# A change to a kernel

A Trainium2 kernel in raw Bass. Each change is traced through the code before it is run; then its result is given, and at the end why.

## The inputs

From the reference program:

~~~python
kernel_name = 'mk_recurrent_d2_jaxref_r4_2cc86b'
~~~

The reference program's inputs, by name, type and shape:

~~~text
L0_attn_hidden: float32 [8, 512, 256]
L0_attn_W_in: float32 [1024, 256]
L0_attn_conv_w: float32 [512, 1, 4]
L0_attn_conv_b: float32 [512]
L0_attn_Wx: float32 [96, 512]
L0_attn_Wdt: float32 [512, 64]
L0_attn_bdt: float32 [512]
L0_attn_A_log: float32 [512, 16]
L0_attn_D: float32 [512]
L0_attn_conv_w_b: float32 [512, 1, 4]
L0_attn_conv_b_b: float32 [512]
L0_attn_Wx_b: float32 [96, 512]
L0_attn_Wdt_b: float32 [512, 64]
L0_attn_bdt_b: float32 [512]
L0_attn_A_b_log: float32 [512, 16]
L0_attn_D_b: float32 [512]
L0_attn_W_out: float32 [256, 512]
L0_ffn_Wr: float32 [8, 256]
L0_ffn_br: float32 [8]
L0_ffn_Wl1: float32 [8, 256, 1024]
L0_ffn_bl1: float32 [8, 1024]
L0_ffn_Wl2: float32 [8, 512, 256]
L0_ffn_bl2: float32 [8, 256]
L0_ffn_biases_N: float32 [8]
L1_attn_ln1_g: float32 [256]
L1_attn_ln1_b: float32 [256]
L1_attn_wq: float32 [256, 256]
L1_attn_wk: float32 [256, 256]
L1_attn_wv: float32 [256, 256]
L1_attn_wo: float32 [256, 256]
L1_attn_ln2_g: float32 [256]
L1_attn_ln2_b: float32 [256]
L1_attn_cms_w1: float32 [3, 256, 1024]
L1_attn_cms_b1: float32 [3, 1024]
L1_attn_cms_w2: float32 [3, 1024, 256]
L1_attn_cms_b2: float32 [3, 256]
L1_ffn_W: float32 [256, 256]
L1_ffn_b: float32 [256]
L1_ffn_V_r: float32 [256, 32]
L1_ffn_C: float32 [256, 32]
~~~

## The kernel

This version passes the check below. Parts that the changes do not touch are left out, as marked.

~~~python
import concourse.bass as bass
from concourse import mybir
from contextlib import ExitStack
P = 128
NB, L, DM = 8, 512, 256
DI, NS, R, KC = 512, 16, 64, 4
NE, HE = 8, 512
NH, HD = 16, 16
LV, HID = 3, 1024
RX = R + 2 * NS
RC = 32
NC = L // P
TC = NB * NC
KD = DM // P
# ... lines 15 to 20 stand in the diff
TPB = -(-(2 * TC + NE - 1) // (NB * RING)) * RING
T0 = (TPB + 1) // 2
NT = TPB * NB - T0
assert NT >= 2 * TC + NE - 1
CW = 0
CB = CW + 2 * DB * KC
BD = CB + 2 * DB
SD = BD + 2 * DB
AL = SD + 2 * DB
# ... lines 30 to 35 left out
class Chain:
    def __init__(self, eng, sem, base=0):
        self.eng, self.sem, self.base, self.n = eng, sem, base, 0
    def mark(self, ins):
        self.n += 1
        ins.then_inc(self.sem, 1)
    def link(self, ins):
        self.mark(ins)
        self.eng.wait_ge(self.sem, self.base + self.n)
def apart(eng, sem):
    eng.sem_inc(sem, 1)
def bass_mamba_moe_then_linear_attention_mlp(nc, x, w_inT, w_xT, w_dtT, w_outT, cols0, rows0, w_rT, wl1, bl1c, wl2, bl2,
# ... lines 48 to 56 left out
    xnT_dram = scratch("xnT_scratch", (NB, P, KD, L))
    xg_dram = scratch("xg_scratch", (NT * P, DM))
    yg_dram = scratch("yg_scratch", (NT * P, DM))
    b_dram = scratch("b_scratch", (2, 2 * NS, L))
# ... lines 61 to 64 left out
    with ctx:
        def sb(name, shape, dt=f32, where=ctx):
            return where.enter_context(nc.sbuf_tensor(name, shape, dt))
        def sem(name):
            return ctx.enter_context(nc.semaphore(name))
        def ps(name, shape, where):
            return where.enter_context(nc.psum_tensor(name, shape, f32))
        ident = sb("ident", [P, P])
        idle = sem("idle")
# ... lines 74 to 77 left out
        def part(at, n, inner):
            return held[:, at:at + n].rearrange("p (k m) -> p k m", m=inner)
# ... lines 80 to 89 left out
        wq_sem, cols1_in = sem("attention_first_weights_in"), sem("attention_cols_in")
        xs_in, head_read, cur_ready, y_in, moe_sum, moe_tanh = (
            sem(n) for n in ("xs_in", "head_read", "cur_ready", "y_in", "moe_sum", "moe_tanh"))
        chain1, var1, std1, n1_ready = (sem(n) for n in ("stage1_chain", "var1", "std1", "n1_ready"))
        HEAD = ("moe", "norm0", "norm1")
        HEAD_LINKS = 13
        def gather(pool, b):
# ... lines 97 to 99 left out
            for c in range(NC):
                for k, dst in enumerate((ya, yb)):
                    nc.gpsimd.indirect_dma_start(
                        out=dst[:, c, :], out_offset=None, in_=yg_dram,
                        in_offset=bass.IndirectOffsetOnAxis(cur[:, k, c:c + 1], 0)).then_inc(y_in, 16)
        def moe_chunk(a, c, ch):
            ch.link(nc.vector.tensor_scalar(xh[:, c, :], ya[:, c, :], share[:, 0, bass.ds(NC * a + c, 1)], None, ALU.mult))
            return nc.vector.scalar_tensor_tensor(out=xh[:, c, :], in0=yb[:, c, :], scalar=share[:, 1, bass.ds(NC * a + c, 1)],
                                                  in1=xh[:, c, :], op0=ALU.mult, op1=ALU.add)
        def moe_tail(dve, a, ch, th, s_in):
            dve.wait_ge(moe_tanh, a + 1)
            dve.wait_ge(xs_in, 32 * (a + 1))
            ch.link(nc.vector.scalar_tensor_tensor(out=xh[:, :, :], in0=th[:, :, :], scalar=1.0, in1=xh[:, :, :],
                                                   op0=ALU.add, op1=ALU.mult))
            ch.link(nc.vector.scalar_tensor_tensor(out=xh[:, :, :], in0=xh[:, :, :], scalar=0.5, in1=s_in[:, :, :],
                                                   op0=ALU.mult, op1=ALU.mult))
# ... lines 116 to 119 left out
        def norm_head(dve, src, ch):
            for c in range(NC):
                last = nc.vector.bn_stats(st1[:, c, :], src[:, c, :])
# ... lines 123 to 128 left out
        def norm_tail(dve, dst, src, a, nth, ch):
            dve.wait_ge(std1, 3 * a + nth + 1)
            ch.link(nc.vector.reciprocal(rs1[:, :], sd1[:, :]))
            for c in range(NC):
                last = nc.vector.tensor_scalar(dst[:, c, :], src[:, c, :], mv1[:, c, 0:1], rs1[:, c:c + 1],
                                               ALU.subtract, ALU.mult)
# ... lines 135 to 140 left out
        def later(number):
            return not (isinstance(number, int) and number == 0)
        lay0 = ExitStack()
        def s0(name, shape, dt=f32):
            return sb(name, shape, dt, lay0)
        w_in = s0("w_in", [P, KD, 2 * DI])
        w_x = s0("w_x", [P, 2, DB, P])
# ... lines 148 to 158 stand in the diff
        with layR:
            def sr(name, shape, dt=f32):
                return sb(name, shape, dt, layR)
            xaT = [sr(f"xaT{i}", [P, KD, L]) for i in range(2)]
            zero = sr("zero", [P, 2048])
            w_r = sr("w_r", [P, KD, NE])
            rows = sr("rows", [P, 2, NE])
# ... lines 166 to 179 left out
            own = sr("own", [P, NT, NE])
            ownf = sr("ownf", [P, NT, 1])
            posf = sr("posf", [P, TC, 1])
            wr_in = sem("routing_in")
            xa_in = [sem(f"xa_in{b}") for b in range(NB)]
            g0, gz, v0 = sem("routing_consts"), sem("zero_tile"), sem("routing_chain")
            var0, std0, xa_ready, aT_ps, aT_ready, aT_out = (sem(n) for n in ("var0", "std0", "xa_ready", "aT_ps", "aT_ready", "aT_out"))
            sc_ps, shift, exped, chosen, cnt_ps = (sem(n) for n in ("sc_ps", "shift", "exped", "chosen", "cnt_ps"))
            aT_outs = [sem("aT_out0"), sem("aT_out1")]
# ... lines 189 to 191 left out
            def _(sp):
# ... lines 193 to 198 left out
                flat = xg_dram.rearrange("(p r) d -> p (r d)", p=P)
                per = NT * DM // TPB
                for i in range(TPB):
                    if i < NB:
                        sp.wait_ge(aT_ready, KD * (i + 1))
                        sp.dma_start(xnT_dram[i], xaT[i % 2][:, :, :]).then_inc(aT_outs[i % 2], 16)
# ... lines 205 to 210 stand in the diff
                sp.dma_start(w_out[:, :, :], w_outT.rearrange("(k p) m -> p k m", p=P)).then_inc(w_sem, 16)
                for q in aT_outs:
                    sp.wait_ge(q, 16 * NB // 2)
                sp.wait_ge(zeroed, 16 * TPB)
            @blockR.gpsimd
            def _(pool):
# ... lines 217 to 224 left out
                step(nc.gpsimd.memset(ident[:, :], 0.0))
                step(nc.gpsimd.affine_select(out=ident[:, :], in_=ident[:, :], compare_op=ALU.not_equal, fill=1.0, base=0,
# ... lines 227 to 234 left out
            def _(act):
                for b in range(NB):
                    act.wait_ge(var0, b + 1)
                    nc.scalar.activation(sd[:, NC * b:NC * (b + 1)], rs[:, NC * b:NC * (b + 1)], ACT.Sqrt).then_inc(std0, 1)
                    for k in range(KD):
# ... lines 240 to 242 left out
                        nc.scalar.activation(xaT[b % 2][:, k, :], bankR[2 * (b % 2) + k][:, :], ACT.Copy).then_inc(aT_ready, 1)
                act.wait_ge(shift, 1)
                nc.scalar.activation(ex[:, :, :], ex[:, :, :], ACT.Exp).then_inc(exped, 1)
            @blockR.vector
            def _(dve):
# ... lines 248 to 250 left out
                for b in range(NB):
# ... lines 252 to 262 left out
                    for c in cs:
                        last = nc.vector.tensor_scalar(xa[:, c, :], xa[:, c, :], mv[:, c, 0:1], rs[:, c:c + 1],
                                                       ALU.subtract, ALU.mult)
# ... lines 266 to 275 left out
                nc.vector.tensor_tensor(ex[:, :, :], sc[:, :, :], red[:, :, :].broadcast_to(whole), ALU.subtract).then_inc(shift, 1)
# ... lines 277 to 289 left out
                for e in range(NE):
                    last = nc.vector.tensor_tensor_scan(cum[:, :, e], ones[:, 0:TC], tmp[:, :, e], 0.0, ALU.mult, ALU.add)
# ... lines 292 to 296 left out
                ch.link(nc.vector.tensor_tensor_scan(ends[:, :, 0], ones[:, 0:NE], ntl[:, :, 0], 0.0, ALU.mult, ALU.add))
                tt(base[:, :, :], ends[:, :, :], ntl[:, :, :], ALU.subtract)
                ch.link(nc.vector.tensor_scalar(base[:, :, :], base[:, :, :], float(P), None, ALU.mult))
# ... lines 300 to 302 left out
                for k, m in enumerate((m0, m1)):
                    tt(tmp[:, :, :], m[:, :, :], cum[:, :, :], ALU.mult)
# ... lines 305 to 309 left out
                tt(own[:, :, :], ends[:, :, 0].rearrange("p (c e) -> p c e", c=1).broadcast_to([P, NT, NE]),
                   iota_t[:, :].rearrange("p (t a) -> p t a", a=1).broadcast_to([P, NT, NE]), ALU.is_le)
                ch.link(nc.vector.reduce_sum(ownf[:, :, :], own[:, :, :], axis=AX))
# ... lines 313 to 316 left out
                tt(ex[:, :, :], ex[:, :, :], red[:, :, :].broadcast_to(whole), ALU.mult)
                tt(tmp[:, :, :], ex[:, :, :], ms[:, :, :], ALU.mult)
                ch.link(nc.vector.reduce_sum(red[:, :, :], tmp[:, :, :], axis=AX))
                ch.link(nc.vector.reciprocal(red[:, :, :], red[:, :, :]))
                tt(ex[:, :, :], ex[:, :, :], red[:, :, :].broadcast_to(whole), ALU.mult)
                for k, m in enumerate((m0, m1)):
                    tt(tmp[:, :, :], m[:, :, :], ex[:, :, :], ALU.mult)
                    ch.link(nc.vector.reduce_sum(share[:, k, :].rearrange("p (c a) -> p c a", a=1), tmp[:, :, :], axis=AX))
            @blockR.tensor
            def _(pe):
# ... lines 327 to 335 left out
                for b in range(NB):
                    pe.wait_ge(xa_ready, b + 1)
                    for k in range(KD):
                        for c in range(NC):
                            last = nc.tensor.transpose(bankR[2 * (b % 2) + k][:, c * P:(c + 1) * P],
                                                       xa[:, NC * b + c, k * P:(k + 1) * P], ident[:, :])
                        last.then_inc(aT_ps, 1)
                    pe.wait_ge(aT_ready, KD * (b + 1))
                    last = scores(b)
                last.then_inc(sc_ps, 1)
                pe.wait_ge(chosen, 1)
                flat = ms[:, :, :].rearrange("p c e -> p (c e)")
                nc.tensor.matmul(bankR[5][:, 0:TC * NE], before[:, :], flat, start=True, stop=True)
                nc.tensor.matmul(bankR[6][:, 0:TC * NE], ones[:, :], flat, start=True, stop=True).then_inc(cnt_ps, 1)
# ... lines 350 to 356 stand in the diff
            u = [s0(f"u{i}", [P, DB, L]) for i in range(2)]
# ... lines 358 to 364 stand in the diff
            so = s0("so", [P, NC, DM])
            w1 = [part(i * N_W1, N_W1, 2 * HE) for i in range(RING)]
            w2 = [part(RING * N_W1 + i * N_W2, N_W2, DM) for i in range(RING)]
            b1 = [s0(f"b1_{i}", [P, 2 * HB]) for i in range(RING)]
            b2 = [s0(f"b2_{i}", [1, DM]) for i in range(RING)]
            xg = [s0(f"xg{i}", [P, DM]) for i in range(RING)]
            yg = [s0(f"yg{i}", [P, DM]) for i in range(RING)]
            xgT = s0("xgT", [P, KD, P])
            sa = s0("sa", [P, HB, P])
            cb = s0("cb", [P, L])
            dA = [ps(f"dA{j}", [P, HF, L], lay0) for j in range(2)]
            hT = [ps(f"hT{i}", [P, DI], lay0) for i in range(2)]
# ... lines 377 to 383 stand in the diff
            dA_ready, dBu_ready, scan_done = sem("dA_ready"), sem("dBu_ready"), sem("scan_done")
            hT_ready, hT_used, yb_ps = sem("hT_ready"), sem("hT_used"), sem("yb_ps")
            cb_in, p_mul, p_add, skip_ready = sem("c_rows_in"), sem("pool_weighed"), sem("pool_added"), sem("skip_ready")
            y_ready, o_ps, so_ready, so_stored = (sem(n) for n in ("y_ready", "o_ps", "so_ready", "so_stored"))
            e_in = [sem(f"expert_in{i}") for i in range(RING)]
            y_st = [sem(f"yg_stored{i}") for i in range(RING)]
            xgT_ps, xgT_ready, a_ps, b_ps, sa_ready, hE_ready, l2_ps, yg_ready = (
                sem(n) for n in ("xgT_ps", "xgT_ready", "a_ps", "b_ps", "sa_ready", "hE_ready", "l2_ps", "yg_ready"))
# ... lines 392 to 396 left out
            PREP = [{s: [] for s in range(2 * NS)} for _ in range(2)]
            def plan(d, what, at):
                for k, s in enumerate(at):
                    PREP[d][s].append((what, k))
            plan(0, "proj", (0, 1, 6, 7))
# ... lines 402 to 409 left out
            plan(1, "silu", (8,))
            plan(1, "xd", (10,))
            plan(1, "dt", (11, 12, 13, 15))
            plan(1, "soft", (15,))
            plan(1, "c", (16,))
            OUT = {0: 0, 2: 1}
            SKIP = (0, 1, 4, 5)
# ... lines 417 to 422 stand in the diff
            def use_of(what, k, d, unit):
                return N_USE * unit + USES[d].index((what, k))
            def soft(eng, d, unit, quarter):
                h = slice(quarter % 2 * DB // 2, (quarter % 2 + 1) * DB // 2)
                if quarter < 2:
                    eng.wait_ge(sp_done, 2 * unit + quarter + 1)
                    eng.tensor_tensor(dt[d][:, h, :], dt[d][:, h, :], u[d][:, h, :], ALU.add).then_inc(dt_sum, 1)
                else:
                    eng.wait_ge(dt_sum, 2 * unit + 2)
                    eng.tensor_tensor(u[d][:, h, :], dt[d][:, h, :], xc[d][:, h, :], ALU.mult).then_inc(u_ready, 1)
            def tile_pieces(d, last):
                out = {s: [] for s in range(2 * NS)}
                every = 5 if last and d == 1 else 6
                for i in range(TPB - T0) if d == 1 else range(-T0, 0):
                    for at, piece in enumerate(("x", "a", "", "b", "gate", "down")):
                        out[every * (i % T0) + at].append((piece, i))
# ... lines 439 to 452 left out
            def _(sp):
# ... lines 454 to 461 left out
                def load_pair(d, p):
                    sp.dma_start(bb[p % 2][:, :, :], b_dram[d, 2 * p:2 * p + 2, :].partition_broadcast(P)).then_inc(bb_in[p % 2], 16)
                def load_c(d, m):
                    sp.dma_start(cb[:, :], b_dram[d, NS + m:NS + m + 1, :].partition_broadcast(P)).then_inc(cb_in, 16)
                def store_b(d, unit):
                    sp.wait_ge(p_used, use_of("xd", 0, d, unit) + 1)
# ... lines 468 to 477 stand in the diff
                load_c(0, POOLN[0])
                sp.wait_ge(dBu_ready, 2)
                load_pair(0, 2)
# ... lines 481 to 486 stand in the diff
                            if n == NS - 2 and unit_is_first(unit):
                                sp.wait_ge(grouped[0], 16 * 2 * EARLY)
                                sp.wait_ge(grouped[1], 16 * 2 * (TC - EARLY))
                                for i in range(RING):
                                    load_tile(i, i)
                            if n == 8 and more:
# ... lines 493 to 496 left out
                            for k, m in enumerate(POOLN):
                                if n == m + 2 and (k < NP - 1 or more):
# ... lines 499 to 507 left out
                            if n % 2 == 0:
                                p = n // 2 + 3
                                if p < NS // 2 or more:
# ... lines 511 to 518 left out
                for dst, src in ((wqkv_sb, wqkv), (wo_sb, wo)):
                    sp.dma_start(dst[:, :, :], src.rearrange("(k p) m -> p k m", p=P)).then_inc(wq_sem, 16)
# ... lines 521 to 526 left out
            def _(pool):
# ... lines 528 to 539 left out
                def weigh(d, unit, k):
# ... lines 541 to 543 left out
                    row = cb[:, :].rearrange("p (a l) -> p a l", a=1).broadcast_to([P, DB, L])
                    nc.gpsimd.tensor_tensor(hs[m % HS][:, :, :], hs[m % HS][:, :, :], row, ALU.mult).then_inc(p_mul, 1)
                def add(d, unit, b, k):
                    m = POOLN[k]
                    pool.wait_ge(p_mul, NP * unit + k + 1)
                    other = ysum
                    if k == 0 and d == 0:
                        other = xc[0]
# ... lines 552 to 556 left out
                    nc.gpsimd.tensor_tensor(ysum[:, :, :], other[:, :, :], hs[m % HS][:, :, :], ALU.add).then_inc(p_add, 1)
# ... lines 558 to 561 left out
                def state(d, unit, b, n):
# ... lines 563 to 572 left out
                    row = bb[n // 2 % 2][:, n % 2:n % 2 + 1, :].broadcast_to([P, DB, L])
                    nc.gpsimd.tensor_tensor(hs[n % HS][:, :, :], u[d][:, :, :], row, ALU.mult).then_inc(dBu_ready, 1)
                def body(b, last):
                    for d, unit, _, more in units(b, last):
                        for n in range(NS):
# ... lines 578 to 584 left out
                            if n >= NS - 3 and more:
# ... lines 586 to 592 left out
            def _(act):
                act.wait_ge(w_sem, 16 * N_W)
                a_cols = cols[:, AL:AL + 2 * DB * NS]
                nc.scalar.activation(a_cols, a_cols, ACT.Exp).then_inc(setup_a, 1)
                act.sem_inc(yg_ready, 1)
                act.wait_ge(hT_used, 2)
                def output(b, h, src):
                    act.wait_ge(o_ps, 2 * b + h + 1)
                    nc.scalar.activation(so[:, 2 * h:2 * h + 2, :], src[:, :].rearrange("p (c d) -> p c d", d=DM), ACT.Copy)\
                      .then_inc(so_ready, 1)
                def prepare(what, k, d, unit, b=0, first=False):
                    if what not in ("silu", "soft"):
                        use = use_of(what, k, d, unit)
# ... lines 606 to 612 stand in the diff
                        nc.scalar.activation(zs[:, k, :], src[:, :], ACT.Silu).then_inc(p_used, 1)
                    elif what == "conv":
                        if k == 0 and not (isinstance(unit, int) and unit < 2):
                            act.wait_ge(p_add, N_ADD * b + (NP if d == 0 else 0))
                        nc.scalar.activation(xc[d][:, k, :], src[:, :], ACT.Identity,
                                             bias=cols[:, CB + DB * d + k:CB + DB * d + k + 1]).then_inc(p_used, 1)
                    elif what == "silu":
                        act.wait_ge(p_used, use_of("conv", DB - 1, d, unit) + 1)
                        nc.scalar.activation(xc[d][:, :, :], xc[d][:, :, :], ACT.Silu).then_inc(xc_ready, 1)
                    elif what == "xd":
                        if not first:
                            act.wait_ge(b_stored, 16 * unit)
                        nc.scalar.activation(xdT[:, :], src[:, :], ACT.Copy).then_inc(p_used, 1)
                    elif what == "c":
                        turned_c = src[:, :].rearrange("p (c n) -> p c n", n=P)[:, :, R + NS:RX]
                        nc.scalar.activation(ct[d][:, :, :], turned_c, ACT.Copy)\
                          .then_inc(p_used, 1)
                    elif what == "dt":
                        if k == 0 and not (isinstance(unit, int) and unit < 2):
                            act.wait_ge(dBu_ready, NS * (unit - 1))
                        bias = cols[:, BD + DB * d + k:BD + DB * d + k + 1]
                        nc.scalar.activation(dt[d][:, k, :], src[:, :], ACT.Relu, bias=bias)
                        nc.scalar.activation(u[d][:, k, :], src[:, :], ACT.Abs, bias=bias).then_inc(p_used, 1)
                        act.wait_ge(p_used, use + 1)
                        nc.scalar.activation(u[d][:, k, :], u[d][:, k, :], ACT.Exp, scale=-1.0).then_inc(a_chain, 1)
                    elif what == "soft":
                        act.wait_ge(a_chain, DB * unit + DB)
                        for h in range(2):
                            half = u[d][:, HF * h:HF * (h + 1), :]
                            nc.scalar.activation(half, half, ACT.Ln, bias=1.0).then_inc(sp_done, 1)
                def decay(d, unit, n, j):
# ... lines 644 to 647 left out
                    for k in range(HF * j, HF * j + HF):
                        at = AL + (d * DB + k) * NS + n
                        if d == 0:
                            dst, src = dA[j][:, k % HF, 1:], dt[d][:, k, 1:]
                        else:
                            dst, src = dA[j][:, HF - 1 - k % HF, 1:], dt[d][:, k, :][:, ::-1][:, 1:]
                        last = nc.scalar.activation(dst, src, ACT.Exp, scale=cols[:, at:at + 1])
                    last.then_inc(dA_ready, 1)
                def skip(d, unit, k):
                    if k == 0:
                        act.wait_ge(u_ready, 2 * unit + 2)
                    at = SD + DB * d + k
                    nc.scalar.activation(xc[d][:, k, :], xc[d][:, k, :], ACT.Copy, scale=cols[:, at:at + 1]).then_inc(skip_ready, 1)
                def tile(piece, b, i):
                    t, r = TPB * b + i, i % RING
                    if piece == "x":
                        act.wait_ge(xgT_ps, t + 1)
                        nc.scalar.activation(xgT[:, :, :], moe[:, 0:DM].rearrange("p (k t) -> p k t", t=P), ACT.Copy)\
# ... lines 666 to 671 left out
                    elif piece == "down":
                        act.wait_ge(l2_ps, t + 1)
                        act.wait_ge(y_st[r], 16 * (TPB // RING * b + i // RING + 1))
                        nc.scalar.activation(yg[r][:, :], moe[:, 0:DM], ACT.Copy).then_inc(yg_ready, 1)
                def body(b, last):
                    for d, unit, tiles, more in units(b, last):
                        for n in range(NS):
                            for j in range(2):
# ... lines 680 to 682 left out
                                elif more:
                                    decay(1 - d, unit + 1, n + 3 - NS, j)
                                if more:
                                    for what, k in PREP[1 - d][s]:
                                        prepare(what, k, 1 - d, unit + 1, b)
# ... lines 688 to 695 left out
                for s in range(2 * NS):
                    for what, k in PREP[0][s]:
                        prepare(what, k, 0, 0, 0, True)
# ... lines 699 to 704 left out
                nc.scalar.activation(xm[:, :, :], xh[:, :, :], ACT.Tanh, scale=0.5).then_inc(moe_tanh, 1)
                act.wait_ge(so_stored, 16 * NB)
                for h, src in enumerate((prep, moe)):
                    output(NB - 1, h, src)
                    act.wait_ge(var1, h + 1)
                    nc.scalar.activation(sd1[:, :], rs1[:, :], ACT.Sqrt).then_inc(std1, 1)
            @block.vector
# ... lines 712 to 722 stand in the diff
                def scan(d, unit, n, j):
                    step = NS * unit + n
                    dve.wait_ge(dA_ready, 2 * step + j + 1)
                    if j == 0:
                        dve.wait_ge(dBu_ready, step + 1)
                    h = hs[n % HS][:, HF * j:HF * j + HF, :].rearrange("p k l -> p (k l)")
                    decay = dA[j][:, :, :].rearrange("p k l -> p (k l)")
                    if d == 1:
                        h = h[:, ::-1]
                    nc.vector.tensor_tensor_scan(h, decay, h, 0.0, ALU.mult, ALU.add).then_inc(scan_done, 1)
                def weigh(d, unit, n, c):
                    if n == 0 and c == 0:
                        dve.wait_ge(p_used, use_of("c", 0, d, unit) + 1)
                    dve.wait_ge(hT_ready, 4 * turned(unit, n) + c + 1)
                    if n == 0 and d == 0:
                        ins = nc.vector.tensor_scalar(yacc[:, c, :], hT[c % 2][:, :], ct[d][:, c, n:n + 1], None, ALU.mult)
                    else:
                        ins = nc.vector.scalar_tensor_tensor(out=yacc[:, c, :], in0=hT[c % 2][:, :], scalar=ct[d][:, c, n:n + 1],
                                                             in1=yacc[:, c, :], op0=ALU.mult, op1=ALU.add)
                    ins.then_inc(hT_used, 1)
                def gate(b, i):
# ... lines 744 to 746 left out
                    for m in range(HB):
                        last = nc.vector.scalar_tensor_tensor(out=sa[:, m, :], in0=moe[:, m * P:(m + 1) * P],
                                                              scalar=b1[r][:, HB + m:HB + m + 1], in1=sa[:, m, :],
                                                              op0=ALU.add, op1=ALU.mult)
                    last.then_inc(hE_ready, 1)
                def finish(b, k):
                    dve.wait_ge(yb_ps, DB * b + k + 1)
                    nc.vector.scalar_tensor_tensor(out=ysum[:, k, :], in0=hT[k % 2][:, :], scalar=0.5, in1=zs[:, k, :],
                                                   op0=ALU.mult, op1=ALU.mult).then_inc(y_ready, 1)
                def body(b, last):
                    for d, unit, tiles, more in units(b, last):
                        for n in range(NS):
                            for j in range(2):
                                if n + 2 < NS:
                                    scan(d, unit, n + 2, j)
                                elif more:
# ... lines 763 to 794 left out
            def _(pe):
                mm = nc.tensor.matmul
                pe.wait_ge(w_sem, 16 * N_W)
                pe.wait_ge(setup_g, 1)
                def prepare(what, k, d, unit, b, first=False):
                    if what in ("silu", "soft"):
                        return
                    use = use_of(what, k, d, unit)
                    if what == "proj" and k == 0:
                        pe.wait_ge(xnT_in, 16 * (b + 1))
                    dst = home(use, first)
                    if not first:
                        pe.wait_ge(p_used, use)
                    else:
                        source = {"conv": ("proj", k), "dt": ("xd", 0), "c": ("xd", 0)}
                        read = use_of(*source[what], d, unit) + 1 if what in source else 0
                        if max(read, use - 3) > 0:
                            pe.wait_ge(p_used, max(read, use - 3))
                    if use_of(what, k, d, 0) == 0 and d == 1 and later(b - 1):
                        pe.wait_ge(so_ready, 2 * (b - 1))
                    if what in ("proj", "gate"):
                        at = (d * DB + k) * P
                        for j in range(KD):
# ... lines 818 to 827 stand in the diff
                            last = mm(dst[:, :], w_x[:, d, j, :], xc[d][:, j, :], start=(j == 0), stop=(j == DB - 1))
                    elif what == "c":
                        for c in range(NC):
                            last = nc.tensor.transpose(dst[:, c * P:(c + 1) * P], xdT[:, c * P:(c + 1) * P], ident[:, :])
                    elif what == "dt":
                        last = mm(dst[:, :], w_dt[:, d, k * P:(k + 1) * P], xdT[:, :], start=True, stop=True)
                    last.then_inc(p_ps, 1)
                def output(h, dst):
                    for c in range(2 * h, 2 * h + 2):
                        for k in range(DB):
                            last = mm(dst[:, DM * (c % 2):DM * (c % 2 + 1)], ysum[:, k, c * P:(c + 1) * P],
                                      w_out[:, k, :], start=(k == 0), stop=(k == DB - 1))
                    last.then_inc(o_ps, 1)
                def turn(unit, n, c):
                    if c == 0:
                        pe.wait_ge(scan_done, 2 * (NS * unit + n) + 4)
                    pe.wait_ge(hT_used, 4 * turned(unit, n) + c + 1)
                    for k in range(DB):
                        last = nc.tensor.transpose(hT[c % 2][:, k * P:(k + 1) * P], hs[n % HS][:, k, c * P:(c + 1) * P], ident[:, :])
                    last.then_inc(hT_ready, 1)
                def tile(piece, b, i):
                    t, r = TPB * b + i, i % RING
                    if piece == "x":
                        pe.wait_ge(e_in[r], 80 * (TPB // RING * b + i // RING + 1))
                        pe.wait_ge(yg_ready, t + 1)
                        for k in range(KD):
                            last = nc.tensor.transpose(moe[:, k * P:(k + 1) * P], xg[r][:, k * P:(k + 1) * P], ident[:, :])
                        last.then_inc(xgT_ps, 1)
                    elif piece in ("a", "b"):
# ... lines 857 to 860 left out
                        at = 0 if piece == "a" else HB
                        for m in range(HB):
                            for k in range(KD):
                                last = mm(moe[:, m * P:(m + 1) * P], w1[r][:, k, (at + m) * P:(at + m + 1) * P], xgT[:, k, :],
                                          start=(k == 0), stop=(k == KD - 1))
                        last.then_inc(a_ps if piece == "a" else b_ps, 1)
                    elif piece == "down":
                        pe.wait_ge(hE_ready, t + 1)
                        for m in range(HB):
                            mm(moe[:, 0:DM], sa[:, m, :], w2[r][:, m, :], start=(m == 0), stop=False)
                        mm(moe[:, 0:DM], one_row[:, :], b2[r][:, :], start=False, stop=True).then_inc(l2_ps, 1)
                def body(b, last_batch):
                    for d, unit, tiles, more in units(b, last_batch):
                        for n in range(NS):
                            for j in range(2):
# ... lines 876 to 880 left out
                                if more:
                                    for what, k in PREP[1 - d][s]:
                                        prepare(what, k, 1 - d, unit + 1, b + 1)
                                for piece, i in tiles[s]:
                                    tile(piece, b, i)
                                if d == 0 and s in OUT and later(b):
                                    if OUT[s] == 0:
                                        pe.wait_ge(y_ready, DB * b)
                                        pe.wait_ge(p_used, N_USE * (unit + 1))
# ... lines 890 to 892 left out
                        if d == 1:
                            pe.wait_ge(hT_used, 4 * NW * (unit + 1) + 2)
                            pe.wait_ge(p_add, N_ADD * (b + 1))
                            for k in range(DB):
                                if k >= 2:
                                    pe.wait_ge(y_ready, DB * b + k - 1)
                                mm(hT[k % 2][:, :], ident[:, :], ysum[:, k, :], start=True, stop=False, skip_group_check=True)
                                for c in range(NC):
                                    last = mm(hT[k % 2][:, c * P:(c + 1) * P], yacc[:, c, k * P:(k + 1) * P], ident[:, :],
                                              start=False, stop=True, skip_group_check=True)
                                last.then_inc(yb_ps, 1)
                for s in range(2 * NS):
                    for what, k in PREP[0][s]:
                        prepare(what, k, 0, 0, 0, True)
                pe.wait_ge(p_used, N_USE)
                batches(pe, body)
                pe.wait_ge(y_ready, DB * NB)
                pe.wait_ge(p_used, 2 * NB * N_USE)
                pe.wait_ge(yg_ready, NT + 1)
                for h, dst in enumerate((prep, moe)):
                    output(h, dst)
        lay1 = ExitStack()
        with lay1:
# ... lines 916 to 930 left out
            xmT = s1("xmT", [P, KD, L])
            hT = s1("hT", [P, KD, L])
            qT = s1("qT", [P, KD, L])
            kT = [s1(f"kT{i}", [P, KD, L]) for i in range(2)]
# ... lines 935 to 939 left out
            yT = s1("yT", [P, KD, L])
            vT = s1("vT", [RC, DM])
            mT = [s1(f"mT{lv}", [P, KD, L]) for lv in range(LV)]
            gl = [s1(f"gl{i}", [P, L]) for i in range(2)]
# ... lines 944 to 946 left out
            wa_sem, wc_sem, set1_g = sem("attention_weights_in"), sem("cms_weights_in"), sem("set1_g")
            o_ready, o_stored, l_used, chain2 = (sem(n) for n in ("o_ready", "o_stored", "l_used", "stage2_chain"))
            bT_ps, bT_ready, qk_ps, q_ready, kv_ps, kv_ready = (sem(n) for n in ("bT_ps", "bT_ready", "qk_ps", "q_ready", "kv_ps", "kv_ready"))
            g_ps, g_sum, g_tanh = (sem(n) for n in ("g_ps", "g_sum", "g_tanh"))
            vT_ps, vT_ready, wf_ps, wf_ready = (sem(n) for n in ("vT_ps", "vT_ready", "wf_ps", "wf_ready"))
            s_ps, sm_ready, m_ps, m_ready, y_ps, vp_ready = (sem(n) for n in ("s_ps", "sm_ready", "m_ps", "m_ready", "y_ps", "vp_ready"))
            yT_ready, wo_ps, n2_ready = (sem(n) for n in ("yT_ready", "wo_ps", "n2_ready"))
            t2_ps, m_in, h_ps, gl_ready, l_ps, l_ready = (sem(n) for n in ("t2_ps", "m_in", "h_ps", "gl_ready", "l_ps", "l_ready"))
# ... lines 955 to 984 left out
            def _(sp):
# ... lines 986 to 992 left out
                for dst, src in ((wf_sb, w_fT), (vr_sb, v_r)):
                    sp.dma_start(dst[:, :, :], src.rearrange("(k p) m -> p k m", p=P)).then_inc(wa_sem, 16)
                sp.dma_start(cf_sb[:, :], c_fT).then_inc(wa_sem, 16)
                sp.dma_start(rows_sb[:, :, :], rows1.partition_broadcast(P)).then_inc(wa_sem, 16)
                for dst, src in ((cms1_sb, cms1), (cms2_sb, cms2)):
                    sp.dma_start(dst[:, :, :, :], src.rearrange("l (k p) m -> p l k m", p=P)).then_inc(wc_sem, 16)
# ... lines 999 to 1039 left out
            def _(act):
                def col(i):
                    return cols_sb[:, i:i + 1]
                def stage1(a, piece, c):
# ... lines 1044 to 1049 left out
                    elif piece == "x":
# ... lines 1051 to 1054 left out
                        for k in range(KD):
                            act.wait_ge(bT_ps, 4 * a + KD + k + 1)
                            nc.scalar.activation(xmT[:, k, :], bank[2 + k][:, :], ACT.Copy).then_inc(bT_ready, 1)
                    elif piece == "kv23" and not later(a):
                        act.wait_ge(vT_ps, 1)
                        nc.scalar.activation(vT[:, :], bank[4][0:RC, 0:DM], ACT.Copy).then_inc(vT_ready, 1)
                    elif piece == "q":
                        for k in range(KD):
                            act.wait_ge(qk_ps, 4 * a + k + 1)
                            nc.scalar.activation(qT[:, k, :], bank[k][:, :], ACT.Copy).then_inc(q_ready, 1)
                    elif piece == "k":
                        for k in range(KD):
# ... lines 1067 to 1069 left out
                            for o in range(2):
                                nc.scalar.activation(kT[o][:, k, :], bank[2 + k][:, :], ACT.Copy, scale=par[:, o:o + 1])\
# ... lines 1072 to 1075 left out
                    elif piece == "state":
                        act.wait_ge(y_ps, NC * a + c + 1)
                        nc.scalar.activation(yT[:, :, c * P:(c + 1) * P], bank[2][:, 0:DM].rearrange("p (k q) -> p k q", q=P), ACT.Copy)\
# ... lines 1079 to 1095 left out
            def _(dve):
                dve.sem_inc(l_used, 1)
                def pair(h):
                    return slice(2 * h, 2 * h + 2)
                def wide(i):
                    return bank[i][:, :].rearrange("p (c d) -> p c d", d=DM)
                def stage1(a, piece, c, ch):
# ... lines 1103 to 1113 left out
                    elif piece in ("kv01", "kv23"):
                        for c in (0, 1) if piece == "kv01" else (2, 3):
# ... lines 1116 to 1118 left out
                            for o in range(2):
                                nc.vector.tensor_tensor(vp[o][:, c, :], bank[KV[c]][:, DM:], vmask[:, o, :], ALU.mult).then_inc(vp_ready, 1)
# ... lines 1121 to 1132 left out
                    elif piece in ("first", "intra", "state"):
# ... lines 1134 to 1136 left out
                        if piece == "state":
                            dve.wait_ge(m_ps, (NC - 1) * a + nxt)
                            nc.vector.tensor_tensor(Ms[:, :, :], bank[3][:, 0:DM].rearrange("p (k m) -> p k m", m=P), hmask[:, :, :],
                                                    ALU.mult).then_inc(m_ready, 1)
                        for r in rs:
# ... lines 1142 to 1144 left out
                            nc.vector.tensor_tensor(sm[:, r, :, :], bank[r % 2][:, :].rearrange("p (h q) -> p h q", q=P), mask[:, :, :],
                                                    ALU.mult).then_inc(sm_ready, 1)
                    elif piece == "silu":
                        dve.wait_ge(g_tanh, a + 1)
                        ch.link(nc.vector.scalar_tensor_tensor(out=gt[:, :, :], in0=th[:, :, :], scalar=1.0, in1=gt[:, :, :],
                                                               op0=ALU.add, op1=ALU.mult))
# ... lines 1151 to 1156 left out
                    elif piece == "norm2":
# ... lines 1158 to 1160 left out
                        ch.link(nc.vector.scalar_tensor_tensor(out=xm[:, :, :], in0=xm[:, :, :], scalar=0.5, in1=gt[:, :, :],
                                                               op0=ALU.mult, op1=ALU.mult))
                        ch.link(nc.vector.tensor_tensor(x1s[:, :, :], x1s[:, :, :], xm[:, :, :], ALU.add))
                def run(a, m):
# ... lines 1165 to 1169 left out
                    if m is not None:
                        dve.wait_ge(o_stored, 16 * (m + 1))
                        apart(dve, idle)
                        for h in range(2):
                            dve.wait_ge(l_ps, 2 * LV * m + 2 * (LV - 1) + h + 1)
                            nc.vector.scalar_tensor_tensor(out=ot[:, pair(h), :], in0=wide(6 + h), scalar=0.5, in1=go[:, pair(h), :],
                                                           op0=ALU.mult, op1=ALU.mult).then_inc(chain2 if h else idle, 1)
# ... lines 1177 to 1188 left out
            def _(pe):
                mm = nc.tensor.matmul
                def turn(src, at, done):
                    for k in range(KD):
                        for c in range(NC):
                            last = nc.tensor.transpose(bank[at + k][:, c * P:(c + 1) * P], src[:, c, k * P:(k + 1) * P], ident[:, :])
                        last.then_inc(done, 1)
                def scores(a, c, rs):
                    cs = slice(c * P, (c + 1) * P)
# ... lines 1198 to 1200 left out
                    for h in range(4):
                        k, o = h // 2, h % 2
                        for r in rs:
                            last = mm(bank[r % 2][:, h * P:(h + 1) * P], kT[o][32 * r:32 * r + 32, k, cs], qT[32 * r:32 * r + 32, k, cs],
# ... lines 1205 to 1207 left out
                def values(a, c):
# ... lines 1209 to 1211 left out
                    for h in range(4):
                        k, o = h // 2, h % 2
                        for r in range(4):
                            last = mm(bank[2][32 * r:32 * r + 32, k * P:(k + 1) * P], vp[o][:, c, k * P + 32 * r:k * P + 32 * r + 32],
                                      sm[:, r, h, :], start=(c == 0 and h == 0), stop=(h == 3), skip_group_check=True)
                    return last
                def stage1(a, piece, c):
# ... lines 1219 to 1222 left out
                    elif piece == "q":
                        pe.wait_ge(bT_ready, 4 * a + 2)
                        for m in range(KD):
                            for k in range(KD):
                                last = mm(bank[m][:, :], wqkv_sb[:, k, m * P:(m + 1) * P], hT[:, k, :], start=(k == 0), stop=(k == KD - 1))
                            last.then_inc(qk_ps, 1)
                    elif piece == "k":
                        if not later(a):
                            pe.wait_ge(vT_ready, 1)
                            for k in range(KD):
                                last = mm(bank[5][:, k * DM:(k + 1) * DM], vT[:, k * P:(k + 1) * P], cf_sb[:, :], start=True, stop=True)
                            last.then_inc(wf_ps, 1)
                        pe.wait_ge(kv_ready, NC * a + NC)
                        for k in range(KD):
                            for c in range(NC):
                                last = nc.tensor.transpose(bank[2 + k][:, c * P:(c + 1) * P], kv[:, c, k * P:(k + 1) * P], ident[:, :])
                            last.then_inc(qk_ps, 1)
                    elif piece in ("kv01", "kv23"):
                        if piece == "kv23" and not later(a):
                            pe.wait_ge(wa_sem, 16 * N_WA)
                            for k in range(KD):
                                last = nc.tensor.transpose(bank[4][0:RC, k * P:(k + 1) * P], vr_sb[:, k, :], ident[:, :])
# ... lines 1245 to 1249 left out
                        for c in (0, 1) if piece == "kv01" else (2, 3):
                            for k in range(KD):
                                last = mm(bank[KV[c]][:, :], hT[:, k, c * P:(c + 1) * P], wqkv_sb[:, k, DM:], start=(k == 0), stop=(k == KD - 1))
                            last.then_inc(kv_ps, 1)
                    elif piece == "gate":
# ... lines 1255 to 1257 left out
                        for c in range(NC):
                            dst = bank[c // 2][:, DM * (c % 2):DM * (c % 2 + 1)]
                            for k in range(KD):
                                last = mm(dst, xmT[:, k, c * P:(c + 1) * P], wf_sb[:, k, :], start=(k == 0), stop=(k == KD - 1))
# ... lines 1262 to 1267 left out
                    elif piece == "intra":
# ... lines 1269 to 1272 left out
                        for k in range(KD) if c >= 1 else ():
                            mm(bank[2][:, k * P:(k + 1) * P], Ms[:, k, :], qT[:, k, c * P:(c + 1) * P],
                               start=(k == 0), stop=False, skip_group_check=True)
                    elif piece == "state":
                        values(a, c).then_inc(y_ps, 1)
                        if c < NC - 1:
                            for k in range(KD):
                                last = mm(bank[3][:, k * P:(k + 1) * P], kv[:, c, k * P:(k + 1) * P],
# ... lines 1281 to 1284 left out
                    elif piece == "wo":
                        pe.wait_ge(yT_ready, NC * a + NC)
                        for c in range(NC):
                            for k in range(KD):
                                last = mm(bank[2 + c // 2][:, DM * (c % 2):DM * (c % 2 + 1)], yT[:, k, c * P:(c + 1) * P], wo_sb[:, k, :],
# ... lines 1290 to 1295 left out
                def up(m, lv, h):
# ... lines 1297 to 1300 left out
                    for k in range(KD):
                        last = mm(bank[4 + h % 2][:, :], cms1_sb[:, lv, k, h * P:(h + 1) * P], mT[lv][:, k, :],
                                  start=(k == 0), stop=(k == KD - 1))
                    last.then_inc(h_ps, 1)
                def down(m, lv, h):
# ... lines 1306 to 1308 left out
                    if lv < LV - 1:
                        for k in range(KD):
                            last = mm(bank[6 + k][:, :], cms2_sb[:, lv, h, k * P:(k + 1) * P], gl[h % 2][:, :],
# ... lines 1312 to 1314 left out
                    else:
                        for c in range(NC):
                            last = mm(bank[6 + c // 2][:, DM * (c % 2):DM * (c % 2 + 1)], gl[h % 2][:, c * P:(c + 1) * P],
# ... lines 1318 to 1342 left out
def kernel(**inputs):
# ... lines 1344 to 1353 left out
    cols0 = _np.concatenate(
        [w[:, 0, :].reshape(DB, P, KC).transpose(1, 0, 2).reshape(P, -1) for w in pair("conv_w", "conv_w_b")]
# ... lines 1356 to 1360 left out
    arrays = {
        "x": a[f0[0] + "hidden"], "w_inT": a[f0[0] + "W_in"].T, "w_xT": _np.stack([w.T for w in pair("Wx", "Wx_b")]),
        "w_dtT": _np.stack([w.T for w in pair("Wdt", "Wdt_b")]), "w_outT": a[f0[0] + "W_out"].T, "cols0": cols0,
# ... lines 1364 to 1378 left out
~~~

## The check

Each version is built for the chip and then run in the instruction-level simulator with its race detector on. The run must end, and the outputs must be finite and agree with the reference within bounds. A version can fail by a data race, a semaphore race, a deadlock, NaN or inf, wrong values, a read of memory that it has not written, or a refusal by the build. The simulator fills memory that was never written with NaN and refuses most reads of bytes that still belong to an earlier tile. The race detector takes semaphore waits and drains, with what follows from them, as order. Queue order serves between TensorE's matmuls and transposes, except in the row-tile case below; on another engine it does not order a compute instruction's write after an earlier compute instruction's read, whatever the distance. It also counts as data races, when nothing orders them, two engines on one PSUM bank and 32-partition quadrant, reads included; two matmuls from different row tiles of one tiling mode into one bank and quadrant; and two Pool instructions in which different Q7 cores both read or both write the same 16 partitions, the cores being counted from each operand's start partition. A wait on an engine's compute instruction covers its earlier compute instructions. Most reads of SBUF or PSUM bytes last written under another tensor's name are refused, padding included.

## Change 1, to the kernel above

~~~diff
--- before.py
+++ after.py
@@ -15,6 +15,7 @@
 DB = DI // P
 HB = HE // P
 HF = DB // 2
+HP = P // 2
 EPS = 1e-5
 RING = 2
 HS = 4
@@ -148,11 +149,12 @@
         w_dt = s0("w_dt", [P, 2, DI])
         w_out = s0("w_out", [P, DB, DM])
         cols = s0("cols", [P, NCOL0])
+        w_tap = s0("w_tap", [P, 2, CB])
         xa = held[:, :].rearrange("p (c d) -> p c d", d=DM)
         N_W1, N_W2, N_YA = KD * 2 * HE, HB * DM, NC * DI
         assert RING * (N_W1 + N_W2) + N_YA <= TC * DM
         w_sem = sem("weights_in")
-        N_W = 6
+        N_W = 10
         placed, zeroed, grouped = sem("placed"), sem("zeroed"), [sem("grouped_early"), sem("grouped_late")]
         EARLY = 18
         layR = ExitStack()
@@ -205,6 +207,9 @@
                     sp.dma_start(flat[:, i * per:(i + 1) * per], zero[:, 0:per]).then_inc(zeroed, 16)
                 sp.dma_start(w_in[:, :, :], w_inT.rearrange("(k p) m -> p k m", p=P)).then_inc(w_sem, 16)
                 sp.dma_start(cols[:, :], cols0).then_inc(w_sem, 16)
+                for g in range(2):
+                    for half in range(2):
+                        sp.dma_start(w_tap[HP * half:HP * (half + 1), g, :], cols0[HP * g:HP * (g + 1), CW:CB]).then_inc(w_sem, 16)
                 for d in range(2):
                     sp.dma_start(w_x[:, d, :, 0:RX], w_xT[d].rearrange("(k p) m -> p k m", p=P)).then_inc(w_sem, 16)
                 sp.dma_start(w_dt[0:R, :, :], w_dtT.rearrange("d r m -> r d m")).then_inc(w_sem, 16)
@@ -350,7 +355,7 @@
         with lay0:
             one_row = s0("one_row", [1, P])
             xnT = s0("xnT", [P, KD, L])
-            xpad = s0("xpad", [P, DB, L + 2 * (KC - 1)])
+            xpad = [s0(f"xpad{g}", [P, DB, L + 2 * (KC - 1)]) for g in range(2)]
             zs = s0("zs", [P, DB, L])
             xc = [s0(f"xc{i}", [P, DB, L]) for i in range(2)]
             dt = [s0(f"dt{i}", [P, DB, L]) for i in range(2)]
@@ -358,7 +363,7 @@
             xdT = s0("xdT", [P, L])
             ct = [s0(f"ct{i}", [P, NC, NS]) for i in range(2)]
             bb = [s0(f"bb{i}", [P, 2, L]) for i in range(2)]
-            taps = s0("taps", [P, 2 * DB * KC, P])
+            taps = s0("taps", [P, 2, DB, 2, KC // 2, HP])
             hs = [s0(f"hs{i}", [P, DB, L]) for i in range(HS)]
             yacc = part(RING * (N_W1 + N_W2), N_YA, DI)
             ysum = s0("ysum", [P, DB, L])
@@ -377,7 +382,7 @@
             moe = ps("moe", [P, 512], lay0)
             prep = ps("prep", [P, 512], lay0)
             setup_v, setup_g, setup_a, taps_ready = sem("setup_v"), sem("setup_g"), sem("setup_a"), sem("taps_ready")
-            xnT_in, p_ps, p_used = sem("xnT_in"), sem("prep_ps"), sem("prep_used")
+            xnT_in, p_ps, p_used, shifted = sem("xnT_in"), sem("prep_ps"), sem("prep_used"), [sem(f"xpad_shifted{k}") for k in range(DB)]
             xc_ready = sem("xc_ready")
             b_stored, bb_in = sem("b_stored"), [sem("bb_in0"), sem("bb_in1")]
             a_chain, sp_done, dt_sum, u_ready = sem("a_chain"), sem("sp_done"), sem("dt_sum"), sem("u_ready")
@@ -417,6 +422,10 @@
             USES = [[use for s in range(2 * NS) for use in PREP[d][s] if use[0] not in ("silu", "soft")] for d in range(2)]
             N_USE = len(USES[0])
             assert N_USE == len(USES[1])
+            def pair_at(d, q):
+                return 2 * q if d == 0 else 2 * (KC - 1) - 1 - 2 * q
+            def tap_of(d, q, early):
+                return pair_at(d, q) + early if d == 0 else 2 * (KC - 1) - pair_at(d, q) - early
             first_banks = [prep, moe, hT[0], hT[1]]
             def home(use, first):
                 return first_banks[use % 4] if first else prep
@@ -468,10 +477,17 @@
                     sp.dma_start(b_dram[d], xdT[R:RX, :]).then_inc(b_stored, 16)
                     sp.wait_ge(b_stored, 16 * (unit + 1))
                     apart(sp, idle)
+                def shift(k, unit):
+                    sp.wait_ge(p_used, use_of("proj", k, 0, unit) + 1)
+                    for g in range(2):
+                        own, other = slice(HP * g, HP * (g + 1)), slice(HP * (1 - g), HP * (2 - g))
+                        sp.dma_start(xpad[g][other, k, KC - 2:KC - 2 + L], xpad[g][own, k, KC - 1:KC - 1 + L]).then_inc(shifted[k], 16)
                 sp.dma_start(xnT[:, :, :], xnT_dram[0]).then_inc(xnT_in, 16)
                 sp.sem_inc(so_stored, 16)
                 for q in y_st:
                     sp.sem_inc(q, 16)
+                for k in range(DB):
+                    shift(k, 0)
                 store_b(0, 0)
                 for p in range(2):
                     load_pair(0, p)
@@ -481,6 +497,10 @@
                 def body(b, last):
                     for d, unit, tiles, more in units(b, last):
                         for n in range(NS):
+                            if d == 1 and more:
+                                for what, k in PREP[0][2 * n] + PREP[0][2 * n + 1]:
+                                    if what == "proj":
+                                        shift(k, unit + 1)
                             if n == NS - 2 and d == 0 and not last:
                                 sp.wait_ge(p_used, use_of("gate", DB - 1, 1, unit + 1) + 1)
                                 sp.dma_start(xnT[:, :, :], xnT_dram[b + 1]).then_inc(xnT_in, 16)
@@ -606,7 +626,10 @@
                         src = home(use, first)
                         act.wait_ge(p_ps, use + 1)
                     if what == "proj":
-                        nc.scalar.activation(xpad[:, k, KC - 1:KC - 1 + L], src[:, :], ACT.Copy).then_inc(p_used, 1)
+                        for g in range(2):
+                            own = slice(HP * g, HP * (g + 1))
+                            last = nc.scalar.activation(xpad[g][own, k, KC - 1:KC - 1 + L], src[own, :], ACT.Copy)
+                        last.then_inc(p_used, 1)
                     elif what == "gate":
                         if k == 0 and later(b):
                             act.wait_ge(y_ready, DB * b)
@@ -712,11 +735,18 @@
             def _(dve):
                 for j in range(2):
                     nc.vector.memset(dA[j][:, :, :], 0.0).then_inc(scan_done, 1)
-                nc.vector.memset(xpad[:, :, 0:KC - 1], 0.0).then_inc(hT_used, 1)
-                nc.vector.memset(xpad[:, :, KC - 1 + L:], 0.0).then_inc(hT_used, 1)
+                for g in range(2):
+                    nc.vector.memset(xpad[g][:, :, :], 0.0).then_inc(hT_used, 1)
                 dve.wait_ge(w_sem, 16 * N_W)
-                for i in range(2 * DB * KC):
-                    nc.vector.tensor_scalar(taps[:, i, :], ident[:, :], cols[:, CW + i:CW + i + 1], None, ALU.mult).then_inc(taps_ready, 1)
+                for d in range(2):
+                    for k in range(DB):
+                        for g in range(2):
+                            for q in range(KC // 2):
+                                for half in range(2):
+                                    rows_ = slice(HP * half, HP * (half + 1))
+                                    at = (d * DB + k) * KC + tap_of(d, q, int(half != g))
+                                    nc.vector.tensor_scalar(taps[rows_, d, k, g, q, :], ident[rows_, rows_], w_tap[rows_, g, at:at + 1],
+                                                            None, ALU.mult).then_inc(taps_ready, 1)
                 dve.wait_ge(setup_a, 1)
                 a_cols = cols[:, AL:AL + 2 * DB * NS]
                 nc.vector.tensor_scalar(a_cols, a_cols, -1.0, None, ALU.mult).then_inc(setup_v, 1)
@@ -818,10 +848,14 @@
                             last = mm(dst[:, :], w_in[:, j, at:at + P], xnT[:, j, :], start=(j == 0), stop=(j == KD - 1))
                     elif what == "conv":
                         if first and k == 0:
-                            pe.wait_ge(taps_ready, 2 * DB * KC)
-                        for t in range(KC):
-                            at = t if d == 0 else 2 * (KC - 1) - t
-                            last = mm(dst[:, :], taps[:, (d * DB + k) * KC + t, :], xpad[:, k, at:at + L], start=(t == 0), stop=(t == KC - 1))
+                            pe.wait_ge(taps_ready, 4 * DB * KC)
+                        if d == 0:
+                            pe.wait_ge(shifted[k], 32 * (b + 1))
+                        for q in range(KC // 2):
+                            at = pair_at(d, q)
+                            for g in range(2):
+                                last = mm(dst[HP * g:HP * (g + 1), :], taps[:, d, k, g, q, :], xpad[g][:, k, at:at + L],
+                                          start=(q == 0), stop=(q == KC // 2 - 1))
                     elif what == "xd":
                         pe.wait_ge(xc_ready, unit + 1)
                         for j in range(DB):
~~~

### Trace

1. Hunks in order.
 - `HP = P // 2` = 64.
 - `w_tap` [128, 2, 32], because CB = 2·DB·KC = 32. `N_W` goes from 6 to 10.
 - Four DMAs from `cols0` into `w_tap` on `w_sem`.
 - `xpad` becomes two tensors of [128, 4, 518].
 - `taps` becomes [128, 2, 4, 2, 2, 64].
 - Four semaphores `shifted[k]`.
 - Helpers `pair_at` and `tap_of`.
 - SP gets `shift`, with four calls at the start and calls in the loop body for d == 1.
 - ACT "proj" writes two half-partition copies.
 - DVE memsets both `xpad` tensors whole and builds 64 tap blocks.
 - PE "conv" becomes four matmuls with M = 64, into halves of one bank.

2. Space. A second `xpad` adds 4·518·4 = 8288 bytes per partition. `taps` falls from 32·128·4 = 16384 to 32·64·4 = 8192. `w_tap` adds 256. The net is +352 bytes in the mamba stage and +256 beside `layR`. The full total cannot be formed, and the growth is small. Four semaphores are added against the 256 on the core, of which some are reserved.

3. Weight loads. The old count is w_in, cols, w_x twice, w_dt, w_out = 6. Four more make 10, so ACT, PE and DVE waiting for `16 * N_W` = 160 wait for all of them. `w_tap[64*half : 64*half+64, g, :]` receives `cols0[64g : 64g+64, 0:32]`, and the four DMAs cover all 128 rows and both g. DVE reads `w_tap` only after its wait at 160, so the bytes are written and ordered.

4. Tap build. For rows r in a half, `ident[rows_, rows_]` is a 64×64 identity, so the block holds column m = r − 64·half times `cols0[64g+m, at]`. All blocks (2·4·2·2·2 = 64) increment `taps_ready`, and PE waits for 4·DB·KC = 64. That agrees. Input, pointer scalar and output all start at partition 0 or all at 64, and there is only one tensor input, so the Trainium skill's VectorE hang over two inputs in different quadrants does not apply. Every byte of `taps` is written.

5. Are the taps the same convolution? Own rows hold x[c−3] at column c. The other rows hold `own[c+1]`, copied to columns 2 to 513 from 3 to 514.
 - d=0, q=0: at=0, own uses tap 0 and other tap 1, which is right since other reads own[at+1+l]. q=1: at=2, taps 2 and 3.
 - d=1: the old position is 6−t. q=0: at=5, own gives tap 1, other reads position 6 with tap 0. q=1: at=3, own gives tap 3, other position 4 with tap 2.
 
 All four taps occur once per direction. `early = int(half != g)` marks the other half, as needed.

6. Edges. The largest column read is 5+511 = 516, below 518. In the other half, columns 0 and 1 should equal own[1], own[2] = 0, and columns from 514 should equal own[515] onward = 0. The whole-tensor memsets leave zeros in both places, and neither ACT (columns 3 to 514) nor the DMA touches them. This also settles reads of unwritten bytes.

7. Who orders the memset? Two memsets still give `hT_used` two increments, and ACT has `act.wait_ge(hT_used, 2)` before its first copy. The shift waits on `p_used`, which comes after that ACT copy. PE waits on `shifted[k]`. The chain is DVE, ACT, SP DMA, PE.

8. ACT "proj". The two copies use partitions 0:64 and 64:128 of PSUM and SBUF with matching starts. Only the second increments `p_used`; a wait on it covers the earlier one on the same engine. The later PE write to the bank waits for `p_used`, so no bank conflict arises.

9. Shift counts. Each shift issues two DMAs of 16, so `shifted[k]` gains 32 per batch. First pass: b = 0, the wait is 32. In the body for batch b with d = 1, PE calls `prepare(..., 1 - d, unit + 1, b + 1)`, so the wait is 32·(b+2), and SP has by then issued the initial shift plus b+1 more. Last batch, d = 1: `more` is false, with neither shift nor conv. The wait takes the full total, as the Trainium skill's DMA page demands: only the full increments mean that the data has landed. Can batch b+1's increments fill batch b's wait? They follow the next proj on PE, which follows the conv that already waited, so no.

10. Reuse of `xpad`. Conv for d = 1 of batch b reads both halves with no `shifted` wait. It follows conv d = 0 on the in-order PE, which waited for each k. The next proj on PE comes after those conv matmuls; ACT overwrites own rows after `p_ps` of that proj; the DMA overwrites other rows after the ACT increment. So DMA and ACT writes are both after the old reads. ACT's overwrite of own rows is also after the earlier DMA's read, through `shifted[k]` and conv. ACT and DMA write disjoint rows of each tensor.

11. Could the new SP waits deadlock? At the start, `shift(k, 0)` needs only proj k, whose inputs (xnT, `w_in`) are issued earlier by SP, and a conv k placed before proj 2 needs only `shift(k)`, already issued in k order. In the body PREP[0] has proj at s = 0, 1, 6, 7, so SP waits at n = 0 and n = 3. The xnT load for the next batch is issued at d = 0, n = 14, earlier in SP order. Pair 3 comes after the n = 0 shifts and pair 4 at n = 2, before the n = 3 ones. `tiles[6]` holds "x" of tile 1, which waits for `e_in` before proj 3 at s = 7. TPB is 10 and T0 is 5, so tile −1 has "down" at s = 29 of d = 0, which allows the load of tile 1 from there. The lines that place tile loads are left out; a load as late as n = 3 would lock against that shift, but nothing printed puts it there.

12. Conv matmuls. The stationary operand is [128, 64], the moving [128, 512], the output 64 partitions by 512 floats in one bank, at partition 0 or 64. All use the full 128 rows, so no two row tiles meet. For q = 0 both halves carry `start`, with both groups then open together. Does the second `start` clear the first's bits? The Trainium skill's PSUM page gives the zero region as bank times the quadrants written: g = 0 clears quadrants 0 and 1, g = 1 clears 2 and 3, and groups in different quadrants are independent. The q = 1 matmuls add properly. `last` is the final matmul in order, so `p_ps` covers both halves. The group check is not skipped here; whether it follows quadrants cannot be settled from the lines.

13. Names. `own` in `shift` and in ACT is local and hides no tensor those functions need.

14. Weighing. Counts, tap indices, edges and reuse all close. The riskiest new access is the DMA write into `xpad[g][other, k, ...]`, closed by `sp.wait_ge(p_used, use_of("proj", k, 0, unit) + 1)` before it and `pe.wait_ge(shifted[k], 32 * (b + 1))` after it. What remains is the unseen SP load placement and the treatment of two interleaved groups in one bank. The forecast is a pass.

Verdict before the run: it passes the check (chance of passing: 77 in 100).

### Result

The version passed the check.

## Why change 1 passed

A near version failed with a semaphore race:

~~~text
SemaphoreRace: PE (I-6450) waits for semaphore $150 xpad_shifted >= 32, which can be met by SP (I-665) (incremented it to 16), SP (I-666) (incremented it to 32) and also by SP (I-668) (incremented it to 48), SP (I-669) (incremented it to 64): on hardware the wait may pass after either.
~~~

From that version to this one:

~~~diff
--- before.py
+++ after.py
@@ -383,5 +383,5 @@
             prep = ps("prep", [P, 512], lay0)
             setup_v, setup_g, setup_a, taps_ready = sem("setup_v"), sem("setup_g"), sem("setup_a"), sem("taps_ready")
-            xnT_in, p_ps, p_used, shifted = sem("xnT_in"), sem("prep_ps"), sem("prep_used"), sem("xpad_shifted")
+            xnT_in, p_ps, p_used, shifted = sem("xnT_in"), sem("prep_ps"), sem("prep_used"), [sem(f"xpad_shifted{k}") for k in range(DB)]
             xc_ready = sem("xc_ready")
             b_stored, bb_in = sem("b_stored"), [sem("bb_in0"), sem("bb_in1")]
@@ -482,5 +482,5 @@
                     for g in range(2):
                         own, other = slice(HP * g, HP * (g + 1)), slice(HP * (1 - g), HP * (2 - g))
-                        sp.dma_start(xpad[g][other, k, KC - 2:KC - 2 + L], xpad[g][own, k, KC - 1:KC - 1 + L]).then_inc(shifted, 16)
+                        sp.dma_start(xpad[g][other, k, KC - 2:KC - 2 + L], xpad[g][own, k, KC - 1:KC - 1 + L]).then_inc(shifted[k], 16)
                 sp.dma_start(xnT[:, :, :], xnT_dram[0]).then_inc(xnT_in, 16)
                 sp.sem_inc(so_stored, 16)
@@ -851,5 +851,5 @@
                             pe.wait_ge(taps_ready, 4 * DB * KC)
                         if d == 0:
-                            pe.wait_ge(shifted, 32 * (DB * b + k + 1))
+                            pe.wait_ge(shifted[k], 32 * (b + 1))
                         for q in range(KC // 2):
                             at = pair_at(d, q)
~~~

The easiest break was the count of shift DMAs. Each `shift(k, unit)` starts two DMAs of 16, and SP goes on to the next k after waiting on `p_used`, not on completion of the previous pair.

In the near version all pairs raised one `shifted`, and conv 0 waited for `32 * (DB * b + k + 1)` = 32. The message says I-665 and I-666 bring the count to 32 and I-668 and I-669 carry it to 48 and 64, so either pair can meet the wait. Those are likely the pairs of k = 0 and k = 1. Conv 0 could then read rows whose copy had not landed.

The rule comes from the message, and the Trainium skill's DMA page agrees: where two DMAs in flight share a semaphore, a wait for less than their full total can pass before the first has landed, since the later one's early engine completions fill the count.

Now each k has `shifted[k]`, and `pe.wait_ge(shifted[k], 32 * (b + 1))` takes the total of everything raised so far on it: 32 at b = 0, met only when both DMAs are complete. The next pair for that k waits in `shift` for the next batch's proj k on `p_used`; PE issues that proj after the conv that made the wait. No later increment can therefore fill it.

The trace in hindsight. The forecast was right. Step 9 decided it: two DMAs per `shifted[k]`, 32 per batch, and the next increments follow a proj that PE issues after the waiting conv. It did not spell out that one semaphore over all k would have raced. The recounts agree: 10 weight DMAs giving 160, 64 tap blocks, +352 bytes, largest column 516. Two doubts stayed open. Step 11 rested on the left-out tile loads; the pass shows that their placement does not lock against the n = 3 shifts. Step 12 left the treatment of two open groups in one bank; the simulator accepted them and the simulated values agreed. The simulator settles nothing about either on a chip; a chip run is not run.

To carry over. When a change adds DMAs that are issued one after another without waiting for completion, check that each increment on a wait's semaphore that the wait does not count is ordered after the wait or after the increments that the wait counts.
